# A change to a kernel

A Trainium2 kernel in raw Bass. Each change is traced through the code before it is run; then its result is given, and at the end why.

## The inputs

The reference program's inputs, by name, type and shape:

~~~text
x: float32 [8, 256, 128]
ctx_768: float32 [8, 512, 96]
mask_BxS2_bf1: bool [8, 512]
g_xattn: float32 [4]
g_ffn: float32 [4]
L0_xattn_Wq: float32 [128, 128]
L0_xattn_bq: float32 [128]
L0_xattn_Wk: float32 [96, 128]
L0_xattn_bk: float32 [128]
L0_xattn_Wv: float32 [96, 128]
L0_xattn_bv: float32 [128]
L0_xattn_Wo: float32 [128, 128]
L0_xattn_bo: float32 [128]
L0_ffn_W_exp: float32 [128, 512]
L0_ffn_b_exp: float32 [512]
L0_ffn_up_weights: float32 [9, 256, 2, 2]
L0_ffn_up_bias: float32 [512]
L0_ffn_down_weights: float32 [9, 256, 2, 2]
L0_ffn_W_con: float32 [512, 128]
L0_ffn_b_con: float32 [128]
L0_ffn_down_bias: float32 [128]
L1_xattn_Wq: float32 [128, 1024]
L1_xattn_Wk: float32 [96, 1024]
L1_xattn_Wv: float32 [96, 1024]
L1_xattn_Wo: float32 [1024, 128]
L1_xattn_bo: float32 [128]
L1_xattn_q_down: float32 [128, 32]
L1_xattn_q_up: float32 [32, 1024]
L1_xattn_q_alpha: float32 [1]
L1_xattn_k_down: float32 [96, 32]
L1_xattn_k_up: float32 [32, 1024]
L1_xattn_k_alpha: float32 [1]
L1_xattn_v_down: float32 [96, 32]
L1_xattn_v_up: float32 [32, 1024]
L1_xattn_v_alpha: float32 [1]
L1_xattn_o_down: float32 [1024, 32]
L1_xattn_o_up: float32 [32, 128]
L1_xattn_o_alpha: float32 [1]
L1_xattn_Wk_ipa: float32 [96, 1024]
L1_xattn_Wv_ipa: float32 [96, 1024]
L1_ffn_w_router: float32 [128, 8]
L1_ffn_w_up: float32 [7, 128, 512]
L1_ffn_w_gate: float32 [7, 128, 512]
L1_ffn_w_down: float32 [7, 512, 128]
L1_ffn_ws_up: float32 [128, 512]
L1_ffn_ws_gate: float32 [128, 512]
L1_ffn_ws_down: float32 [512, 128]
L2_xattn_Wq: float32 [128, 1024]
L2_xattn_Wk: float32 [96, 1024]
L2_xattn_Wv: float32 [96, 1024]
L2_xattn_Wo: float32 [1024, 128]
L2_xattn_bo: float32 [128]
L2_ffn_col_emb: float32 [16, 128]
L2_ffn_gate_w1: float32 [128, 64]
L2_ffn_gate_b1: float32 [64]
L2_ffn_gate_w2: float32 [64, 16]
L2_ffn_gate_b2: float32 [16]
L2_ffn_W_cols: float32 [16, 128, 32]
L2_ffn_b_cols: float32 [16, 32]
L2_ffn_proj_w: float32 [512, 128]
L2_ffn_proj_b: float32 [128]
L2_ffn_ln_g: float32 [128]
L2_ffn_ln_b: float32 [128]
L3_xattn_Wq: float32 [128, 128]
L3_xattn_Wk: float32 [96, 128]
L3_xattn_Wv: float32 [96, 128]
L3_xattn_Wo: float32 [128, 128]
L3_ffn_Wr: float32 [128, 8]
L3_ffn_br: float32 [8]
L3_ffn_W_up: float32 [4, 128, 341]
L3_ffn_b_up: float32 [4, 341]
L3_ffn_W_down: float32 [8, 341, 128]
L3_ffn_b_down: float32 [8, 128]
~~~

## The kernel

This version passes the check below. Parts that the changes do not touch are left out, as marked.

~~~python
from contextlib import ExitStack
import numpy as np
import concourse.bass as bass
from concourse import mybir
ALU = mybir.AluOpType
ACT = mybir.ActivationFunctionType
AXX = mybir.AxisListType.X
F32 = mybir.dt.float32
F16 = mybir.dt.float16
BF16 = mybir.dt.bfloat16
U8 = mybir.dt.uint8
U32 = mybir.dt.uint32
I32 = mybir.dt.int32
P = 128
B, SQ, D = 8, 256, 128
SK, DC = 512, 96
QT = SQ // P
KC = SK // P
NT = B * QT
HEADS = 16
# ... lines 21 to 24 left out
IPA = 4
RANK = 32
HIDE_ROW, HIDE_KEY = 30000.0, -30000.0
W_SCALE = 64.0
# ... lines 29 to 31 left out
def alloc(nc, ctx, name):
    def sb(n, shape, dt=F32):
        return ctx.enter_context(nc.sbuf_tensor(f"{name}_{n}", shape, dt))
    def ps(n, shape, dt=F32):
        return ctx.enter_context(nc.psum_tensor(f"{name}_{n}", shape, dt))
    def sem(n):
        SEMAPHORES.append(nc.alloc_semaphore(f"{name}_{n}"))
        return SEMAPHORES[-1]
    return sb, ps, sem
# ... lines 41 to 44 left out
    return ap[b] if isinstance(b, int) else ap[bass.ds(b, 1)].rearrange("a p n -> (a p) n")
LEAD = 10
# ... lines 47 to 52 stand in the diff
        self.opening_fill, self.lead_fill, self.step_fill = opening_fill, lead_fill, step_fill
        self.name, self.clip, self.bias, self.mask, self.out_bias, self.gate = name, clip, bias, mask, out_bias, gate
        self.dh = D // HEADS
        self.scale = self.dh ** -0.5
        self.shift_k = MASK_K if mask else 1.0
        self.turns = {}
        for key in self.bank_order():
# ... lines 60 to 66 stand in the diff
            out += {0: [("XT", b + 2)], 3: [("Q", b + 2)], 12: [("K", b + 2)], 14: [("V", b + 2)]}.get(h, [])
        if 1 <= b <= B:
# ... lines 69 to 75 stand in the diff
        out = self.opening()
        for n in self.steps():
            out += self.bank_uses(n)
        return out
    def filled(self, n):
# ... lines 81 to 101 stand in the diff
        kst = [sb(f"kst{i}", [P, NG, SK], F16) for i in range(3)]
        qst = [sb(f"qst{i}", [P, NG, SQ], F16) for i in range(3)]
# ... lines 104 to 109 left out
        r_sum, r_rows = sb("r_sum", [P, 4 * HEADS]), sb("r_rows", [P, QT, 2, P])
        row_ps = [ps(f"row_ps{i}", [P, QT, SK]) for i in range(2)]
# ... lines 112 to 120 stand in the diff
        rows_ready, max_ready = sem("rows_ready"), sem("max_ready")
        parts_step, parts_ready = sem("parts_step"), sem("parts_ready")
# ... lines 123 to 135 left out
        loads = [(wk[0:DC, :], dram["Wk"]), (wv[0:DC, :], dram["Wv"])]
# ... lines 137 to 140 left out
        if sh.out_bias:
            loads.append((bo[:, :], dram["bo"].unsqueeze(0)))
        @block.sync
        def _(sp):
            def load_ctx(p):
# ... lines 146 to 152 stand in the diff
                    sp.wait_ge(k_stacked, 16 * p)
                for s, part in enumerate((k_hi, k_lo, k_hi)):
                    sp.dma_start(rows[s], part[:, :]).then_inc(k_written, 16)
# ... lines 156 to 188 stand in the diff
                if p >= 1:
                    full(pool, ("XT", p - 1))
                for t in range(QT):
                    at = p * QT + t
                    ins = pool.tensor_scalar(xn[:, t, :], x_res[:, at, :], mv[:, at, 0:1], rstd[:, at:at + 1],
                                             ALU.subtract, ALU.mult)
                ins.then_inc(xn_ready, 1)
            def split_max(k):
                raw, kept, out = neg_max[k % 4][:, :, :], kept_max[:, :, :], shift_parts[k % 2]
                first, second = (out[:, :, :, 25 + i].rearrange("p t h -> p h t") for i in range(2))
# ... lines 199 to 207 left out
                else:
                    pool.tensor_scalar(first, raw, 1.0 / sh.shift_k, None, ALU.mult)
                    pool.tensor_scalar(kept, raw, 1.0 / sh.shift_k, None, ALU.mult).then_inc(parts_step, 1)
# ... lines 211 to 216 stand in the diff
            pool.wait_ge(zeroed, 1)
            for v in vst:
                sums = v[:, :, :, 2 * sh.dh:2 * sh.dh + 2].rearrange("p c (s i j) w -> p (c s) i j w", s=2, i=2)
                for i in range(2):
# ... lines 221 to 229 stand in the diff
                    split_max((n + 5) // HG)
                if h == 12 and 2 <= b + 3 < B:
                    normalise(b + 3)
# ... lines 233 to 237 left out
                if folding and n >= HEADS:
                    for _ in range(1 if n % 3 == 0 else 2):
# ... lines 240 to 242 left out
                        elif rows_done < folding.row_ops:
                            folding.row_op(pool, rows_done)
                            rows_done += 1
            if folding:
# ... lines 247 to 252 stand in the diff
                if name == "XT":
                    act.copy(xnT[:, :], bank[:, 0:SQ]).then_inc(bank_free, 1)
                elif name == "Q":
                    if p:
                        act.wait_ge(q_written, 48 * p)
                    act.activation(q_hi[:, :], bank[:, 0:SQ], ACT.Identity, bias=bq[:, 0:1]).then_inc(q_hi_ready, 1)
# ... lines 259 to 262 left out
                elif name == "V":
                    if p >= 3:
                        act.wait_ge(pv_ready, NG * (p - 2))
                    dst = vst[p % 3][:, :, :, :].rearrange("p c (s i j) w -> p (c s) i j w", s=2, i=2)
# ... lines 267 to 279 stand in the diff
                b, h = divmod(n, HEADS)
# ... lines 281 to 285 left out
                if 0 <= n < STEPS:
                    if n >= PROBS:
                        act.wait_ge(pv_ready, (n - PROBS) // HG + 1)
                    for half in range(2):
                        act.wait_ge(st_ready, 2 * n + half + 1)
                        act.activation(probs[n % PROBS][:, 2 * half:2 * half + 2, :], st_ps[half][:, :, :], ACT.Exp,
                                       scale=sh.scale).then_inc(exp_ready, 1)
# ... lines 293 to 298 left out
        def _(pe):
            def use(key):
# ... lines 301 to 303 left out
                if name == "XT":
                    pe.wait_ge(xn_ready, p + 1)
# ... lines 306 to 384 left out
            def keep_busy(r, count):
                for _ in range(count):
# ... lines 387 to 396 stand in the diff
                    pe.wait_ge(max_ready, min(n + LEAD - 1, STEPS))
                keep_busy(n + LEAD, sh.lead_fill if n < HG else sh.step_fill if n < STEPS and sh.filled(n) else 0)
# ... lines 399 to 410 left out
        def _(dve):
            def take(key):
# ... lines 413 to 425 left out
                elif name == "MT":
                    u = p // NG
                    dst = qst[u % 3][:, p % NG, :]
                    dve.tensor_tensor(dst, bank[:, :].bitcast(F16)[:, 0:SQ], dst, ALU.add).then_inc(bank_free, 1)
# ... lines 430 to 437 left out
                elif name == "OP":
                    x = x_res[:, p * QT:(p + 1) * QT, :]
                    dve.scalar_tensor_tensor(x, bank[:, 0:QT * D].rearrange("p (t n) -> p t n", t=QT),
                                             gates[:, sh.gate:sh.gate + 1], x, ALU.mult, ALU.add).then_inc(bank_free, 1)
            def measure(b):
# ... lines 443 to 447 left out
                for t in range(b * QT, (b + 1) * QT):
                    dve.bn_aggr(after[1][:, t, :], after[0][:, t, :])
            if sh.bias:
                for c in ctxb:
                    dve.memset(c[DC:DC + 1, :], 1.0)
            else:
                dve.memset(bq[:, :], 0.0)
# ... lines 455 to 471 stand in the diff
                    if r % HG == 0 and r >= 4 * HG:
# ... lines 473 to 486 left out
PAIRS = HEADS // 2
# ... lines 488 to 492 left out
class Wide:
    def __init__(self, name, ipa, gate):
        self.name, self.ipa, self.gate = name, ipa, gate
        self.scale = 64 ** -0.5
        self.keys = SK - IPA if ipa else SK
        self.turns, self.hi_turns = {}, {}
        for n in self.steps():
            for key in self.uses(n):
                self.turns[key] = len(self.turns)
                if key[0] in ("K", "Q", "XT"):
                    self.hi_turns[key] = len(self.hi_turns)
# ... lines 504 to 514 left out
        b, at = divmod(n, PAIRS)
# ... lines 516 to 521 left out
        if at in (3, 4) and b == B:
# ... lines 523 to 526 left out
def wide_attention(nc, sh, dram, res, const, ready):
    x_res, gates, after = res
    ident, identh, ones, eps = const
    ipa = sh.ipa
    with ExitStack() as ctx:
        sb, ps, sem = alloc(nc, ctx, sh.name)
        wo, gated_bo, tails, sel_sum, sel_r = ready.wo, ready.bo, ready.tails, ready.sel_sum, ready.sel_r
# ... lines 534 to 538 left out
        ctxb = [sb(f"ctxb{i}", [P, SK]) for i in range(2)]
        ctx_hi, ctx_lo = ([sb(f"ctx_{part}{i}", [P, SK], F16) for i in range(2)] for part in ("hi", "lo"))
        mv = ready.mv
        lnv, rstd = sb("lnv", [P, NT]), sb("rstd", [P, NT])
# ... lines 543 to 568 left out
        preset, g_written, g_loaded = sem("preset"), sem("g_written"), sem("g_loaded")
        ctx_loaded, ctx_step, ctx_ready = [sem(f"ctx_loaded{i}") for i in range(2)], sem("ctx_step"), sem("ctx_ready")
        rstd_ready, xn_ready = sem("rstd_ready"), sem("xn_ready")
# ... lines 572 to 593 left out
            def load_ctx(b):
                if b >= 2:
                    sp.wait_ge(ctx_ready, b - 1)
                sp.dma_start(ctxb[b % 2][0:DC, :], dram["ctxT"][b]).then_inc(ctx_loaded[b % 2], 16)
# ... lines 598 to 948 left out
            def normalise(b, t):
                if b and t == 0:
                    full(dve, ("XT", b - 1))
                at = b * QT + t
                ins = dve.tensor_scalar(xn[:, t, :], x_res[:, at, :], mv[:, at, 0:1], rstd[:, at:at + 1],
                                        ALU.subtract, ALU.mult)
                if t == QT - 1:
                    ins.then_inc(xn_ready, 1)
# ... lines 957 to 1039 left out
def layernorm_all(nc, name, x_res, xn, xnT, const, mv, loads, later=()):
    ident, _, _, _, _, eps = const
    with ExitStack() as ctx:
        sb, ps, sem = alloc(nc, ctx, name + "n")
        lnv, rstd = sb("lnv", [P, NT]), sb("rstd", [P, NT])
        turned = [ps(f"turned{i}", [P, 4, P]) for i in range(2)]
        loaded = sem("loaded")
        rstd_ready = sem("rstd_ready")
        xn_ready = sem("xn_ready")
# ... lines 1049 to 1090 left out
    def __init__(self, nc, ctx, name, w):
        sb, _, sem = alloc(nc, ctx, name)
        hidden, stages = self.hidden, self.stages
        self.w = w
        self.w_exp, self.w_conT, self.b_exp = sb("w_exp", [P, hidden]), sb("w_conT", [P, hidden]), sb("b_exp", [1, hidden])
        self.up_bias, self.rows = sb("up_bias", [1, hidden]), sb("rows", [P, 2, D])
        self.up, self.down = sb("up", [P, stages, 1024]), sb("down", [P, stages, 1024])
        self.t = sb("t", [P, 4, hidden // 2])
        self.t_row = sb("t_row", [1, 4, hidden // 2])
        self.loaded = sem("loaded")
        self.matrix_step, self.row_step = sem("matrix_step"), sem("row_step")
    def load(self, act):
        w = self.w
        loads = [(self.w_exp[:, :], w["W_exp"]), (self.w_conT[:, :], w["W_conT"]), (self.b_exp[:, :], w["b_exp"].unsqueeze(0)),
                 (self.up_bias[:, :], w["up_bias"].unsqueeze(0)), (self.rows[:, 0, :], w["b_con"].partition_broadcast(P)),
                 (self.rows[:, 1, :], w["down_bias"].partition_broadcast(P))]
        for dst, src in ((self.up, w["up_weights"]), (self.down, w["down_weights"])):
            for n in range(self.stages):
                loads.append((dst[:, n, :], src[n].rearrange("k o i -> (k o i)").partition_broadcast(P)))
        for dst, src in loads:
# ... lines 1111 to 1114 left out
        wv = w.rearrange("p (b s o i) -> p b s o i", s=n, o=2, i=2)
        first, second = divmod(which, 2)
# ... lines 1117 to 1127 left out
        ins = eng.tensor_tensor(v[:, :, second, :], part[2 * second], part[2 * second + 1], ALU.add)
# ... lines 1129 to 1131 left out
        k, which = divmod(k, 6)
# ... lines 1133 to 1141 left out
        n, which = divmod(k, 6)
# ... lines 1143 to 1146 left out
    def __init__(self, nc, ctx, name, dram, ipa):
        def sb(n, shape, dt=F32):
            return ctx.enter_context(nc.sbuf_tensor(f"{name}_{n}", shape, dt, side="right"))
        _, _, sem = alloc(nc, ctx, name)
        inner = HEADS * 64
        self.wo, self.bo = sb("wo", [P, PAIRS, D]), sb("bo", [P, D])
        self.wq_pair, self.wk_pair, self.wv_pair = ([sb(f"{n}_{part}", [P, inner], F16) for part in ("hi", "lo")]
                                                    for n in ("wq", "wk", "wv"))
        self.tails = [sb(f"tail{m}", [P, SK], F16) for m in range(2)]
        self.low_rows = sb("low_rows", [P, 1])
        self.sel_sum, self.sel_r = sb("sel_sum", [P, 4, 32]), sb("sel_r", [P, PAIRS, P], F16)
        self.stats, self.mv = sb("stats", [P, NT, 6]), sb("mv", [P, NT, 2])
        if ipa:
            self.ki, self.vi = sb("ki", [P, PAIRS, B * IPA]), sb("vi", [P, PAIRS, B * IPA])
            self.sel_w = sb("sel_w", [P, B, HEADS * IPA])
            self.g_all = sb("g_all", [B * IPA, HEADS, D])
        self.wq, self.wk, self.wv = (sb(n, [P, inner]) for n in ("wq", "wk", "wv"))
        self.loaded, self.split_hi, self.split_lo = sem("loaded"), sem("split_hi"), sem("split_lo")
        self.splits = ((self.wk_pair, self.wk, DC), (self.wq_pair, self.wq, P), (self.wv_pair, self.wv, DC))
        self.loads = [(self.wk[0:DC, :], dram["Wk"]), (self.wq[:, :], dram["Wq"]), (self.wv[0:DC, :], dram["Wv"]),
                      (self.wo[:, :, :], dram["Wo"].rearrange("(i p) n -> p i n", p=P)),
                      (self.tails[0][:, :], dram["tail"][0]), (self.tails[1][:, :], dram["tail"][1]),
                      (self.low_rows[:, :], dram["low_rows"]), (self.sel_sum[:, :, :], dram["sel_sum"]),
                      (self.sel_r[:, :, :], dram["sel_r"]), (self.bo[:, :], dram["bo"].partition_broadcast(P))]
# ... lines 1171 to 1179 left out
    def __init__(self, nc, ctx, name, dram, ready, ident):
        def sb(n, shape, dt=F32):
            return ctx.enter_context(nc.sbuf_tensor(f"{name}_{n}", shape, dt, side="right"))
        _, ps, sem = alloc(nc, ctx, name)
        inner = HEADS * 64
        self.ready, self.ident = ready, ident
        self.wki, self.wvi, self.wide = sb("wki", [P, inner]), sb("wvi", [P, inner]), sb("wide", [P, inner])
        self.wqT = sb("wqT", [P, PAIRS, D])
        self.small, self.alpha = sb("small", [P, D]), sb("alpha", [P, 4])
        self.ctx_ipa = sb("ctx_ipa", [P, B, IPA])
        self.ps = [ps(f"ps{i}", [P, 512]) for i in range(4)]
        self.rows = {n: slice(RANK * i, RANK * (i + 1)) for i, n in enumerate("qkvo")}
        self.first, self.second, self.scaled = sem("first"), sem("second"), sem("scaled")
        self.product, self.merged, self.setup_pe, self.setup_sb = (
            sem(n) for n in ("product", "merged", "setup_pe", "setup_sb"))
        self.first_loads, self.second_loads = ready.loads[0:2], ready.loads[2:]
        for n in "kqvo":
            loads = [(self.wide[self.rows[n], :], dram["o_downT" if n == "o" else f"{n}_up"]),
                     (self.small[self.rows[n], 0:D if n in "qo" else DC], dram["o_up" if n == "o" else f"{n}_downT"])]
            if n in "kq":
                self.first_loads = self.first_loads + loads
            else:
                self.second_loads = self.second_loads + loads
        self.first_loads = self.first_loads + [(self.alpha[:, i:i + 1], dram[f"{n}_alpha"].partition_broadcast(P))
                                               for i, n in enumerate("qkvo")]
        self.second_loads = self.second_loads + [
            (self.wki[0:DC, :], dram["Wk_ipa"]), (self.wvi[0:DC, :], dram["Wv_ipa"]),
            (self.ctx_ipa[0:DC, :, :], dram["ctxT"].rearrange("b c n -> c b n")[:, :, SK - IPA:SK])]
    def issue(self, sp):
        for dst, src in self.first_loads:
            sp.dma_start(dst, src).then_inc(self.first, 16)
        for dst, src in self.second_loads:
            sp.dma_start(dst, src).then_inc(self.second, 16)
# ... lines 1213 to 1217 left out
        at = 2 * (k % 2)
# ... lines 1219 to 1250 left out
        at = 0 if second else 2
# ... lines 1252 to 1265 left out
        at = 2 * (k % 2)
# ... lines 1267 to 1292 left out
        at = 0 if second else 2
# ... lines 1294 to 1297 left out
    ident, _, _, _, ones, eps = const
    chunks, hidden = NT // 4, 512
    with ExitStack() as ctx:
        sb, ps, sem = alloc(nc, ctx, name)
        merge = Merge(nc, ctx, name + "w", ahead_dram, ahead, ident)
        stats, mv, lnv, rstd = sb("stats", [P, NT, 6]), sb("mv", [P, NT, 2]), sb("lnv", [P, NT]), sb("rstd", [P, NT])
        xn, x_hi, x_lo = sb("xn", [P, NT, D]), sb("x_hi", [P, NT * P], F16), sb("x_lo", [P, NT * P], F16)
        w_hi, w_lo = sb("w_hi", [P, hidden], F16), sb("w_lo", [P, hidden], F16)
        w_con, bias = sb("w_con", [P, 4, D]), sb("bias", [P, 4])
# ... lines 1307 to 1311 left out
        stats_ready, rstd_ready, xn_ready = sem("stats_ready"), sem("rstd_ready"), sem("xn_ready")
        turned, hi_ready, lo_ready = sem("turned"), sem("hi_ready"), sem("lo_ready")
        w_step, w_ready, row_step, shifted = sem("w_step"), sem("w_ready"), sem("row_step"), sem("shifted")
        up_ready, hid_ready, y_ready, y_taken = sem("up_ready"), sem("hid_ready"), sem("y_ready"), sem("y_taken")
# ... lines 1316 to 1336 left out
                def keep_busy(count):
                    for _ in range(count):
                        pe.matmul(up_ps[0][:, :], dense[:, 0:P], dense[:, :], start=True, stop=True)
# ... lines 1340 to 1438 left out
                def normalise(k):
                    for t in range(4 * k, 4 * k + 4):
                        ins = dve.tensor_scalar(xn[:, t, :], x_res[:, t, :], mv[:, t, 0:1], rstd[:, t:t + 1], ALU.subtract, ALU.mult)
                    ins.then_inc(xn_ready, 1)
# ... lines 1443 to 1495 left out
    def __init__(self):
        shared = [("shared", t) for t in range(NT)]
        self.jobs = shared[:AHEAD] + [("routed", i) for i in range(TILES)] + shared[AHEAD:]
        self.step_of = {job: s for s, job in enumerate(self.jobs)}
# ... lines 1500 to 1503 left out
def expert_ffn(nc, name, x_res, gates, const, io, coming, w):
    ident, ones = const[0], const[4]
    hidden = 512
    sh = Routed()
    jobs, steps = sh.jobs, len(sh.jobs)
    with ExitStack() as ctx:
        sb, ps, sem = alloc(nc, ctx, name)
# ... lines 1511 to 1515 left out
        wr, iota, before = sb("wr", [P, 8]), sb("iota", [P, 8]), sb("before", [P, P])
# ... lines 1517 to 1527 left out
        with ExitStack() as c2:
# ... lines 1529 to 1557 left out
            with nc.Block() as block:
# ... lines 1559 to 1664 left out
                    def split(n):
                        act.activation(wg_hi[:, n, :], wg[:, n, :], ACT.Copy, scale=W_SCALE)
                        act.activation(wu_hi[:, n, :], wu[:, n, :], ACT.Copy, scale=W_SCALE).then_inc(w_hi_ready, 1)
# ... lines 1668 to 1699 left out
                def _(dve):
                    def over_experts(a):
                        return a[:, :].unsqueeze(2).broadcast_to([P, NT, 8])
                    def split(n, k):
                        dve.wait_ge(w_hi_ready, k)
                        for src, hi, lo in ((wg, wg_hi, wg_lo), (wu, wu_hi, wu_lo)):
                            ins = dve.scalar_tensor_tensor(lo[:, n, :], src[:, n, :], W_SCALE, hi[:, n, :], ALU.mult, ALU.subtract)
                        ins.then_inc(w_ready, 1)
# ... lines 1708 to 1786 left out
                    for s in range(steps + 2):
                        if 2 <= s < steps:
                            hidden_values(s)
                        ahead = sh.routed_at(s + 2)
                        if ahead is not None:
                            dve.wait_ge(xt_hi_ready, ahead + 1)
# ... lines 1793 to 1804 left out
                    for k in range(4):
                        dve.wait_ge(got[k], 16 * 4)
                        for t in range(4 * k, 4 * k + 4):
                            dve.scalar_tensor_tensor(x_res[:, t, :], yg[:, t, :], w_tok[:, t:t + 1], x_res[:, t, :],
                                                     ALU.mult, ALU.add).then_inc(summed, 1)
                        for t in range(4 * k, 4 * k + 4):
                            dve.wait_ge(summed, t + 1)
                            ins = dve.bn_stats(coming.stats[:, t, :], x_res[:, t, :])
                        ins.then_inc(next_stats, 1)
# ... lines 1814 to 1820 stand in the diff
    half = NT // 2
    with ExitStack() as ctx:
        sb, ps, sem = alloc(nc, ctx, name)
        identh = io["identh"]
        col_emb, ce2, ce_s = sb("col_emb", [cols, D]), sb("ce2", [cols, D]), sb("ce_s", [cols, D])
# ... lines 1826 to 1831 left out
        proj_w, proj_b = sb("proj_w", [P, 4, D]), sb("proj_b", [P, D])
        ln_g, ln_b, iota = sb("ln_g", [P, D]), sb("ln_b", [P, D]), sb("iota", [P, cols])
        mv, lnv, rstd = io["mv"], sb("lnv", [P, NT]), sb("rstd", [P, NT])
# ... lines 1835 to 1837 left out
        gl, th, lg, z, eq, at, d, tz, num, den = (sb(n, [P, half, cols]) for n in (
            "gl", "th", "lg", "z", "eq", "at", "d", "tz", "num", "den"))
        top, first, total, p_top = sb("top", [P, half]), sb("first", [P, half]), sb("total", [P, half]), sb("p_top", [P, NT])
# ... lines 1841 to 1844 left out
        stats2, mv2, lnv2, rstd2 = sb("stats2", [P, NT, 6]), sb("mv2", [P, NT, 2]), sb("lnv2", [P, NT]), sb("rstd2", [P, NT])
# ... lines 1846 to 1850 left out
        ce_step, ce_ready, rstd_ready, rows_ready = (
            sem(n) for n in ("ce_step", "ce_ready", "rstd_ready", "rows_ready"))
        w_step, w1_ready, w_ready = sem("w_step"), sem("w1_ready"), sem("w_ready")
        xn_ready, turned, hi_ready, lo_ready = sem("xn_ready"), sem("turned"), sem("hi_ready"), sem("lo_ready")
        hg_ready, hg_taken, routed, act_route, choice = (
            sem(n) for n in ("hg_ready", "hg_taken", "routed", "act_route", "choice"))
        masked, mask_taken, up_ready, hid_ready = sem("masked"), sem("mask_taken"), sem("up_ready"), sem("hid_ready")
# ... lines 1858 to 1863 stand in the diff
            def _(sp):
                for dst, src in ((col_emb[:, :], w["col_emb"]), (w1[:, :], w["gate_w1"]), (b1[:, :], w["gate_b1"].unsqueeze(1)),
                                 (w2[:, :], w["gate_w2"]), (b2[:, :], w["gate_b2"].partition_broadcast(P)),
                                 (iota[:, :], io["c_iota16"])):
                    sp.dma_start(dst, src).then_inc(early, 16)
                for dst, src in ((w_cols[:, :].rearrange("p (c n) -> p c n", c=cols), w["W_cols"].rearrange("c p n -> p c n")),
                                 (b_cols[:, :], w["b_colsT"]),
                                 (expand[:, :, :], io["c_expand"]),
                                 (proj_w[:, :, :], w["proj_w"].rearrange("(c p) n -> p c n", p=P)),
# ... lines 1873 to 1878 stand in the diff
                pool.tensor_scalar(w1[:, :], w1[:, :], W_SCALE, None, ALU.mult).then_inc(w1_ready, 1)
# ... lines 1880 to 1885 left out
                pool.tensor_scalar(ln_b[:, :], ln_b[:, :], gates[:, 6:7], None, ALU.mult).then_inc(gain_ready, 1)
# ... lines 1887 to 1889 left out
                for k in range(chunks):
                    four = [P, 4, D]
                    pool.wait_ge(xn_ready, k + 1)
                    pool.tensor_tensor(xb[:, 4 * k:4 * k + 4, :], xn[:, 4 * k:4 * k + 4, :],
                                       proj_b[:, :].unsqueeze(1).broadcast_to(four), ALU.add).then_inc(xb_ready, 1)
                for k in range(chunks):
                    x = x_res[:, 4 * k:4 * k + 4, :]
                    pool.tensor_tensor(x, x, ln_b[:, :].unsqueeze(1).broadcast_to(four), ALU.add).then_inc(shifted, 1)
            @block.tensor
            def _(pe):
                def turn(k):
                    pe.wait_ge(xn_ready, k + 1)
# ... lines 1902 to 1963 left out
                def keep_busy(count):
                    for _ in range(count):
                        pe.matmul(up_ps[0][:, :], dense[:, 0:P], dense[:, :], start=True, stop=True)
# ... lines 1967 to 1993 left out
                for k in range(chunks):
                    if k == 1:
                        turn_mask(1)
                    for i in range(4):
# ... lines 1998 to 2003 stand in the diff
                    act.wait_ge(turned, k + 1)
# ... lines 2005 to 2011 left out
                def gate_value(h):
                    act.wait_ge(choice, HALF_STEPS * h + 1)
                    act.activation(th[:, :, :], gl[:, :, :], ACT.Tanh, scale=0.5).then_inc(act_route, 1)
                def distance(h):
                    act.wait_ge(choice, HALF_STEPS * h + 6)
                    act.activation(tz[:, :, :], d[:, :, :], ACT.Tanh, scale=0.5).then_inc(act_route, 1)
                def take_mask(h):
                    act.wait_ge(masked, h + 1)
                    act.activation(mask_T[h][:, :], mask_ps[:, :].bitcast(F16)[0:cols, :], ACT.Copy, scale=W_SCALE).then_inc(mask_taken, 1)
                def hidden_values(k, c):
# ... lines 2022 to 2025 left out
                    act.activation(hid[k % 2][c][:, :], up_ps[n % 2][:, :], ACT.Gelu, bias=b_cols[:, c:c + 1], scale=1.0 / W_SCALE)\
                       .then_inc(hid_ready, 1)
                act.wait_ge(early, 16 * 6)
                act.activation(w1_hi[:, :], w1[:, :], ACT.Copy, scale=W_SCALE).then_inc(w_step, 1)
                act.wait_ge(ce_step, 2)
                act.activation(ce_ln[:, :], ce_n[:, :], ACT.Ln).then_inc(ce_step, 1)
# ... lines 2032 to 2038 left out
                act.activation(norm_r[:, :], ln2[:, :], ACT.Exp, scale=-0.5).then_inc(rows_ready, 1)
# ... lines 2040 to 2046 left out
                act.activation(w_hi[:, :], w_cols[:, :], ACT.Copy, scale=W_SCALE).then_inc(w_step, 1)
# ... lines 2048 to 2062 left out
                for k in range(2, chunks):
                    for c in range(4):
                        hidden_values(k, c)
                act.wait_ge(y_step, 2 * chunks)
# ... lines 2067 to 2072 stand in the diff
                    return a.unsqueeze(2).broadcast_to([P, of, cols])
                def normalise(k):
                    for t in range(4 * k, 4 * k + 4):
                        ins = dve.tensor_scalar(xn[:, t, :], x_res[:, t, :], mv[:, t, 0:1], rstd[:, t:t + 1], ALU.subtract, ALU.mult)
                    ins.then_inc(xn_ready, 1)
# ... lines 2078 to 2082 left out
                def choose(h):
                    done = HALF_STEPS * h
                    tiles = slice(half * h, half * (h + 1))
# ... lines 2086 to 2088 left out
                    dve.tensor_tensor(lg[:, :, :], route_ps[h][:, 1, :, :], over(xn_r[:, tiles]), ALU.mult).then_inc(choice, 1)
                    dve.wait_ge(choice, done + 2)
                    dve.wait_ge(act_route, 2 * h + 1)
                    dve.scalar_tensor_tensor(z[:, :, :], th[:, :, :], 0.5, lg[:, :, :], ALU.mult, ALU.add).then_inc(choice, 1)
# ... lines 2093 to 2106 left out
                def weigh(h):
                    done = HALF_STEPS * h
                    tiles = slice(half * h, half * (h + 1))
# ... lines 2110 to 2156 left out
                dve.tensor_scalar(ce_s[:, :], col_emb[:, :], ce_r[:, 0:1], None, ALU.mult).then_inc(ce_step, 1)
# ... lines 2158 to 2177 left out
                dve.wait_ge(last, 2)
                dve.wait_ge(centred, chunks)
# ... lines 2180 to 2186 stand in the diff
    chosen = NT * P // experts
    rounds, tries = 10, 7
    spans = [(0, P), (P, P), (2 * P, width - 2 * P)]
    with ExitStack() as ctx:
        sb, ps, sem = alloc(nc, ctx, name)
# ... lines 2192 to 2196 left out
        same, before, masks = sb("same", [P, P]), sb("before", [P, P]), sb("masks", [P, rounds * tries], U32)
# ... lines 2198 to 2202 left out
        loaded, wu_loaded, wd_loaded = sem("loaded"), sem("wu_loaded"), sem("wd_loaded")
        rows_stored, out_stored = sem("rows_stored"), sem("out_stored")
        loads = [(wr[:, :], w["Wr"], loaded), (br[:, :], w["br"].partition_broadcast(P), loaded), (same[:, :], io["c_same"], loaded),
# ... lines 2206 to 2208 left out
        for c, (at, n) in enumerate(spans):
# ... lines 2210 to 2337 left out
        with ExitStack() as c2:
# ... lines 2339 to 2353 left out
            with nc.Block() as block:
# ... lines 2355 to 2447 left out
                def _(act):
# ... lines 2449 to 2453 left out
                    def hidden_values(g):
                        for c, (_, n) in enumerate(spans):
# ... lines 2456 to 2459 left out
                            act.activation(mid[g % 2][c][0:n, :], up_ps[k % 2][0:n, :], ACT.Silu, bias=bu[0:n, c, g:g + 1],
                                           scale=1.0 / W_SCALE).then_inc(mid_ready, 1)
# ... lines 2462 to 2509 left out
def program(nc, io, layers):
    SEMAPHORES.clear()
    with ExitStack() as ctx:
        sb, ps, sem = alloc(nc, ctx, "top")
        x_res = sb("x_res", [P, NT, D])
        gates = sb("gates", [P, 8])
        gates_in = sb("gates_in", [P, 8])
        ident, bsel, ones = sb("ident", [P, P]), sb("bsel", [P, P]), sb("ones", [P, SK])
        identb, identh = sb("identb", [P, P], BF16), sb("identh", [P, P], F16)
        cvec, eps = sb("cvec", [P, 2]), sb("eps", [P, 1])
        mask_in, mask_f = sb("mask_in", [B, SK], U8), sb("mask_f", [B, SK])
        mask_h = sb("mask_h", [B, SK], F16)
        dense = sb("dense", [P, SK], F16)
        zeros = sb("zeros", [P, D])
        after = sb("stats", [P, NT, 6]), sb("mv", [P, NT, 2])
        loaded, ready, stored = sem("loaded"), sem("ready"), sem("stored")
        mask_rows = io["scratch_mask"]
        zeroed, slots_cleared = sem("zeroed"), sem("slots_cleared")
        io = io | {"slots_cleared": slots_cleared, "mv": after[1]}
        with nc.Block() as block:
# ... lines 2530 to 2555 left out
            def _(dve):
                dve.memset(ones[:, :], 1.0)
                dve.memset(dense[:, :], 1.0)
                dve.memset(zeros[:, :], 0.0).then_inc(zeroed, 1)
                dve.memset(eps[:, :], EPS)
                dve.wait_ge(loaded, 7 * 16)
# ... lines 2562 to 2565 left out
        const = (ident, identb, cvec, bsel, ones, eps)
        def weights(prefix, names):
            return {n: io[f"{prefix}_{n}"] for n in names}
        def narrow_io(layer):
            return weights(f"{layer}_xattn", "Wq Wk Wv Wo_rows".split()) | {
                "ctxT": io["ctxT"], "sel": io["c_sel"], "k_scr": io[f"scratch_{layer}x_k"],
                "q_scr": io[f"scratch_{layer}x_q"]}
# ... lines 2573 to 2577 left out
        l2_io = wide_io | {"tail": io["c_tail"]} | weights("L2_xattn", wide_names)
        early = ExitStack()
        with ExitStack() as c2:
            folding = Butterflies(nc, c2, "L0w", weights("L0_ffn", "W_exp b_exp up_weights up_bias down_weights W_conT b_con "
# ... lines 2582 to 2588 stand in the diff
                ahead = WideWeights(nc, early, "L1w", l1_io, True)
                butterfly_ffn(nc, "L0f", x_res, gates, const, folding, ahead, l1_io, dense)
        if 2 in layers:
            wide_attention(nc, Wide("L1x", ipa=True, gate=1), l1_io, (x_res, gates, after), (ident, identh, ones, eps), ahead)
        early.close()
        if 3 in layers:
            ahead = WideWeights(nc, early, "L2w", l2_io, False)
            expert_ffn(nc, "L1f", x_res, gates, const, io, ahead,
                       weights("L1_ffn", "w_router w_up w_gate w_down ws_up ws_gate ws_down".split()))
        nc.clear_and_free_semaphores(SEMAPHORES)
        SEMAPHORES.clear()
        nc.all_engine_barrier()
# ... lines 2601 to 2613 stand in the diff
def constants():
    row = np.arange(P)
# ... lines 2616 to 2632 left out
    sel = np.zeros((P, HEADS), np.float32)
# ... lines 2634 to 2661 left out
def kernel(**inputs):
# ... lines 2663 to 2679 left out
    io = {n: nc.dram_tensor(f"in_{n}", a.shape, mybir.dt.from_np(a.dtype), kind="ExternalInput").ap()
          for n, a in arrays.items()}
    io["scratch_mask"] = nc.dram_tensor("scratch_mask", (B, SK), F16).ap()
    io["x_slots"] = nc.dram_tensor("x_slots", (TILES * P + NT * P, D), F32).ap()
    io["y_slots"] = nc.dram_tensor("y_slots", (TILES * P + 1, D), F32).ap()
    io["xn_rows"] = nc.dram_tensor("xn_rows", (NT * P, D), F32).ap()
    io["scratch_r"] = nc.dram_tensor("scratch_r", (HEADS, SQ), F32).ap()
    io["scratch_g"] = nc.dram_tensor("scratch_g", (64, B, D), F32).ap()
    for name in ("L0x", "L3x"):
        io[f"scratch_{name}_k"] = nc.dram_tensor(f"scratch_{name}_k", (32 * HEADS, SK), F16).ap()
        io[f"scratch_{name}_q"] = nc.dram_tensor(f"scratch_{name}_q", (32 * HEADS, SQ), F16).ap()
    io["out"] = nc.dram_tensor("out_x", (B, SQ, D), F32, kind="ExternalOutput").ap()
# ... lines 2692 to 2694 left out
~~~

## The check

Each version is built for the chip and then run in the instruction-level simulator with its race detector on. The run must end, and the outputs must be finite and agree with the reference within bounds. A version can fail by a data race, a semaphore race, a deadlock, NaN or inf, wrong values, a read of memory that it has not written, or a refusal by the build. The simulator fills memory that was never written with NaN and refuses most reads of bytes that still belong to an earlier tile.

## Change 1, to the kernel above

~~~diff
--- before.py
+++ after.py
@@ -47,6 +47,7 @@
 STEPS = B * HEADS
 PROBS = 8
 CLIP_ROOM = 75.0
+LEAD_USES = {-10: [("V", 0)], -9: [("XT", 1)], -8: [("K", 1)], -7: [("Q", 1)], -6: [("V", 1)]}
 class Narrow:
     def __init__(self, name, clip, bias, mask, out_bias, gate, opening_fill, lead_fill, step_fill, fill_always):
         self.fill_always = fill_always
@@ -60,7 +61,7 @@
             self.turns[key] = len(self.turns)
     def bank_uses(self, n):
         b, h = divmod(n, HEADS)
-        out = []
+        out = LEAD_USES.get(n, [])[:]
         if h % 4 == 1 and 0 <= (n + 3) // HG < STEPS // HG:
             out.append(("MT", (n + 3) // HG))
         if 0 <= n and b + 2 < B:
@@ -69,7 +70,7 @@
             out += {6: [("S", b - 1)], 8: [("R", b - 1)], 10: [("OP", b - 1)]}.get(h, [])
         return out
     def opening(self):
-        return [("K", 0), ("XT", 0), ("Q", 0), ("XT", 1), ("V", 0), ("K", 1), ("Q", 1), ("V", 1)]
+        return [("K", 0), ("XT", 0), ("Q", 0)]
     def steps(self):
         return range(-LEAD, STEPS + 12)
     def bank_order(self):
@@ -81,21 +82,46 @@
         return self.fill_always or not self.bank_uses(n - 1)
     def dve_caps(self, n):
         return True
-def narrow_attention(nc, sh, dram, res, const, folding=None):
+class NarrowAhead:
+    tiles = 2 * QT
+    def __init__(self, nc, ctx, name, dram):
+        def sb(n, shape, dt=F32):
+            return ctx.enter_context(nc.sbuf_tensor(f"{name}_{n}", shape, dt, side="right"))
+        _, _, sem = alloc(nc, ctx, name)
+        self.wq, self.wk, self.wv, self.wo = sb("wq", [P, D]), sb("wk", [P, D]), sb("wv", [P, D]), sb("wo", [P, 2, D])
+        self.sel, self.ctxb = sb("sel", [P, HEADS]), [sb(f"ctxb{i}", [P, SK]) for i in range(2)]
+        self.stats, self.mv = sb("stats", [P, NT, 6]), sb("mv", [P, NT, 2])
+        self.lnv, self.rstd = sb("lnv", [P, NT]), sb("rstd", [P, NT])
+        self.loaded, self.ctx_loaded = sem("loaded"), [sem(f"ctx_loaded{i}") for i in range(2)]
+        self.loads = [(self.wk[0:DC, :], dram["Wk"]), (self.wv[0:DC, :], dram["Wv"]), (self.wq[:, :], dram["Wq"]),
+                      (self.wo[:, :, :], dram["Wo_rows"]), (self.sel[:, :], dram["sel"])]
+        self.ctxT = dram["ctxT"]
+    def issue(self, sp):
+        for dst, src in self.loads:
+            sp.dma_start(dst, src).then_inc(self.loaded, 16)
+        for p in range(2):
+            sp.dma_start(self.ctxb[p][0:DC, :], self.ctxT[p]).then_inc(self.ctx_loaded[p], 16)
+def narrow_attention(nc, sh, dram, res, const, folding=None, ahead=None):
     x_res, gates, after = res
     ident, identh, ones, eps, dense = const
     clip, mask = sh.clip, sh.mask
     rk = DC + 1 if sh.bias else DC
     with ExitStack() as ctx:
         sb, ps, sem = alloc(nc, ctx, sh.name)
-        wq, wk, wv = sb("wq", [P, D]), sb("wk", [P, D]), sb("wv", [P, D])
-        wo = sb("wo", [P, 2, D])
         bq = sb("bq", [P, 1])
         bo = sb("bo", [1, D]) if sh.out_bias else None
-        sel = sb("sel", [P, HEADS])
-        ctxb = [sb(f"ctxb{i}", [P, SK]) for i in range(2)]
-        stats, mv = sb("stats", [P, NT, 6]), sb("mv", [P, NT, 2])
-        lnv, rstd = sb("lnv", [P, NT]), sb("rstd", [P, NT])
+        if ahead:
+            wq, wk, wv, wo, sel, ctxb = ahead.wq, ahead.wk, ahead.wv, ahead.wo, ahead.sel, ahead.ctxb
+            stats, mv, lnv, rstd = ahead.stats, ahead.mv, ahead.lnv, ahead.rstd
+        else:
+            wq, wk, wv = sb("wq", [P, D]), sb("wk", [P, D]), sb("wv", [P, D])
+            wo = sb("wo", [P, 2, D])
+            sel = sb("sel", [P, HEADS])
+            ctxb = [sb(f"ctxb{i}", [P, SK]) for i in range(2)]
+            stats, mv = sb("stats", [P, NT, 6]), sb("mv", [P, NT, 2])
+            lnv, rstd = sb("lnv", [P, NT]), sb("rstd", [P, NT])
+        tiles = range(ahead.tiles if ahead else 0, NT)
+        rest = slice(tiles.start, NT)
         xn, xnT = sb("xn", [P, QT, D]), sb("xnT", [P, SQ])
         k_hi, k_lo = sb("k_hi", [P, SK], F16), sb("k_lo", [P, SK], F16)
         q_hi, q_lo = sb("q_hi", [P, SQ], F16), sb("q_lo", [P, SQ], F16)
@@ -112,9 +138,13 @@
         st_ps = [ps(f"st_ps{i}", [P, KC // 2, SQ]) for i in range(2)]
         u_ps = ps("u_ps", [P, 2, SQ])
         bank = ps("bank", [P, 512])
-        loaded, preset, stats_ready, rstd_ready = sem("loaded"), sem("preset"), sem("stats_ready"), sem("rstd_ready")
+        preset, stats_ready, rstd_ready = sem("preset"), sem("stats_ready"), sem("rstd_ready")
         zeroed = sem("zeroed")
-        ctx_loaded, xn_ready = [sem(f"ctx_loaded{i}") for i in range(2)], sem("xn_ready")
+        if ahead:
+            loaded, ctx_loaded = ahead.loaded, ahead.ctx_loaded
+        else:
+            loaded, ctx_loaded = sem("loaded"), [sem(f"ctx_loaded{i}") for i in range(2)]
+        xn_ready = sem("xn_ready")
         bank_full, bank_free = sem("bank_full"), sem("bank_free")
         q_hi_ready, q_written, q_stacked = sem("q_hi_ready"), sem("q_written"), sem("q_stacked")
         k_hi_ready, k_written, k_stacked = sem("k_hi_ready"), sem("k_written"), sem("k_stacked")
@@ -146,7 +176,7 @@
                 if p >= 2:
                     full(sp, ("V", p - 2))
                 sp.dma_start(ctxb[p % 2][0:DC, :], dram["ctxT"][p]).then_inc(ctx_loaded[p % 2], 16)
-            def stack_k(p):
+            def write_k(p):
                 rows = k_scr.rearrange("(h s d) n -> s h d n", h=HEADS, s=4)
                 been_read(sp, ("K", p))
                 if p:
@@ -156,33 +186,39 @@
                 if mask:
                     sp.dma_start(rows[3][:, 0, :], dram["mask_rows"][p].unsqueeze(0).broadcast_to([HEADS, SK]))\
                       .then_inc(k_written, 16)
+            def load_k(p):
                 sp.wait_ge(k_written, 16 * k_writes * (p + 1))
                 if p >= 3:
                     sp.wait_ge(st_ready, 2 * HEADS * (p - 2))
                 sp.dma_start(kst[p % 3][:, :, :], k_scr.rearrange("(g p) n -> p g n", g=NG)).then_inc(k_stacked, 16)
-            def stack_q(p):
+            def write_q(p):
                 rows = q_scr.rearrange("(h s d) n -> s h d n", h=HEADS, s=4)
                 been_read(sp, ("Q", p))
                 if p:
                     sp.wait_ge(q_stacked, 16 * p)
                 for s, part in enumerate((q_hi, q_hi, q_lo)):
                     sp.dma_start(rows[s], part[:, :]).then_inc(q_written, 16)
+            def load_q(p):
                 sp.wait_ge(q_written, 48 * (p + 1))
                 if p >= 3:
                     sp.wait_ge(st_ready, 2 * HEADS * (p - 2))
                 sp.dma_start(qst[p % 3][:, :, :], q_scr.rearrange("(g p) n -> p g n", g=NG)).then_inc(q_stacked, 16)
-            load_ctx(0)
-            for dst, src in loads:
-                sp.dma_start(dst, src).then_inc(loaded, 16)
-            load_ctx(1)
-            stack_k(0)
-            stack_q(0)
-            stack_k(1)
-            stack_q(1)
+            if not ahead:
+                load_ctx(0)
+                for dst, src in loads:
+                    sp.dma_start(dst, src).then_inc(loaded, 16)
+                load_ctx(1)
+            for p in range(2):
+                write_k(p)
+                write_q(p)
+                load_k(p)
+                load_q(p)
             for p in range(2, B):
                 load_ctx(p)
-                stack_q(p)
-                stack_k(p)
+                write_q(p)
+                load_q(p)
+                write_k(p)
+                load_k(p)
         @block.gpsimd
         def _(pool):
             def normalise(p):
@@ -211,6 +247,8 @@
                 pool.wait_ge(parts_step, k + 1)
                 pool.tensor_tensor(second, kept, first, ALU.subtract).then_inc(parts_ready, 1)
             folded = rows_done = 0
+            if ahead:
+                normalise(0)
             for v in vst:
                 ins = pool.memset(v[:, :, :, :], 0.0)
             ins.then_inc(zeroed, 1)
@@ -221,9 +259,12 @@
                     ins = pool.memset(sums[:, :, i, :, i], 1.0)
             ins.then_inc(preset, 1)
             pool.wait_ge(preset, 2)
+            if ahead:
+                normalise(1)
             pool.wait_ge(rstd_ready, 2)
-            normalise(0)
-            normalise(1)
+            if not ahead:
+                normalise(0)
+                normalise(1)
             for n in sh.steps():
                 b, h = divmod(n, HEADS)
                 if n % 4 == 3 and 0 <= (n + 5) // HG < STEPS // HG:
@@ -247,6 +288,11 @@
                 assert folded == folding.matrix_ops and rows_done == folding.row_ops
         @block.scalar
         def _(act):
+            def scales():
+                act.wait_ge(stats_ready, 2)
+                act.activation(lnv[:, rest], mv[:, rest, 1], ACT.Ln, bias=eps[:, 0:1]).then_inc(rstd_ready, 1)
+                act.wait_ge(rstd_ready, 1)
+                act.activation(rstd[:, rest], lnv[:, rest], ACT.Exp, scale=-0.5).then_inc(rstd_ready, 1)
             def take(key):
                 full(act, key)
                 name, p = key
@@ -267,13 +313,15 @@
                     src = bank[:, :].rearrange("p (c i j d) -> p c i j d", c=2 * KC, i=2, j=HG)
                     act.copy(dst[:, :, 0, :, 0:sh.dh], src[:, :, 0])
                     act.copy(dst[:, :, 1, :, sh.dh:2 * sh.dh], src[:, :, 1]).then_inc(bank_free, 1)
-            act.wait_ge(stats_ready, 2)
-            act.activation(lnv[:, :], mv[:, :, 1], ACT.Ln, bias=eps[:, 0:1]).then_inc(rstd_ready, 1)
-            act.wait_ge(rstd_ready, 1)
-            act.activation(rstd[:, :], lnv[:, :], ACT.Exp, scale=-0.5).then_inc(rstd_ready, 1)
-            act.wait_ge(preset, 2)
+            if not ahead:
+                scales()
+            if not sh.bias:
+                act.wait_ge(preset, 1)
             for key in sh.opening():
                 take(key)
+            if ahead:
+                scales()
+            act.wait_ge(preset, 2)
             if folding:
                 folding.load(act)
             for n in sh.steps():
@@ -387,10 +435,11 @@
                     pe.matmul(row_ps[r % 2][:, 0, :], dense[:, 0:P], dense[:, :], start=True, stop=True)
             keep_busy(1, sh.opening_fill[0])
             pe.wait_ge(loaded, 16 * len(loads))
-            pe.wait_ge(preset, 2)
-            for key in sh.opening():
+            if sh.bias:
+                pe.wait_ge(preset, 2)
+            for at, key in enumerate(sh.opening()):
                 use(key)
-                keep_busy(1, sh.opening_fill[1])
+                keep_busy(1, sh.opening_fill[1 + at])
             for n in sh.steps():
                 b, h = divmod(n, HEADS)
                 if n + LEAD >= 2:
@@ -455,17 +504,22 @@
             for part in shift_parts:
                 ins = dve.memset(part[:, :, :, :], 0.0)
             ins.then_inc(preset, 1)
-            for t in range(NT):
-                ins = dve.bn_stats(stats[:, t, :], x_res[:, t, :])
-            ins.then_inc(stats_ready, 1)
-            dve.wait_ge(stats_ready, 1)
-            for t in range(NT):
-                ins = dve.bn_aggr(mv[:, t, :], stats[:, t, :])
-            ins.then_inc(stats_ready, 1)
+            def statistics():
+                for t in tiles:
+                    ins = dve.bn_stats(stats[:, t, :], x_res[:, t, :])
+                ins.then_inc(stats_ready, 1)
+                dve.wait_ge(stats_ready, 1)
+                for t in tiles:
+                    ins = dve.bn_aggr(mv[:, t, :], stats[:, t, :])
+                ins.then_inc(stats_ready, 1)
+            if not ahead:
+                statistics()
             dve.wait_ge(loaded, 16 * len(loads))
             for key in sh.opening():
                 if key[0] in ("Q", "K"):
                     take(key)
+            if ahead:
+                statistics()
             for n in sh.steps():
                 r = n + LEAD
                 if r < STEPS:
@@ -1814,7 +1868,7 @@
                         dve.wait_ge(next_stats, k + 1)
                         for t in range(4 * k, 4 * k + 4):
                             dve.bn_aggr(coming.mv[:, t, :], coming.stats[:, t, :])
-def column_ffn(nc, name, x_res, gates, const, io, w, dense):
+def column_ffn(nc, name, x_res, gates, const, io, w, dense, ahead):
     ident, _, _, _, ones, eps = const
     cols, neurons, gate_dim = 16, 32, 64
     hidden, chunks = cols * neurons, NT // 4
@@ -1858,6 +1912,7 @@
         gain_ready, xb_ready, shifted = sem("gain_ready"), sem("xb_ready"), sem("shifted")
         y_ready, y_taken, y_step, last = sem("y_ready"), sem("y_taken"), sem("y_step"), sem("last")
         weighed, centred = sem("weighed"), sem("centred")
+        next_rows, next_rstd = sem("next_rows"), sem("next_rstd")
         HALF_STEPS = 14
         with nc.Block() as block:
             @block.sync
@@ -1873,6 +1928,7 @@
                                  (proj_b[:, :], w["proj_b"].partition_broadcast(P)),
                                  (ln_g[:, :], w["ln_g"].partition_broadcast(P)), (ln_b[:, :], w["ln_b"].partition_broadcast(P))):
                     sp.dma_start(dst, src).then_inc(late, 16)
+                ahead.issue(sp)
             @block.gpsimd
             def _(pool):
                 pool.wait_ge(w_step, 1)
@@ -1998,6 +2054,8 @@
                         if k + 1 < chunks:
                             up(k + 1, i)
                         down(k, i)
+                pe.wait_ge(hid_ready, 4 * chunks)
+                keep_busy(24)
             @block.scalar
             def _(act):
                 def upper(k):
@@ -2067,6 +2125,11 @@
                 act.activation(lnv2[:, :], mv2[:, :, 1], ACT.Ln, bias=eps[:, 0:1]).then_inc(last, 1)
                 act.wait_ge(last, 1)
                 act.activation(rstd2[:, :], lnv2[:, :], ACT.Exp, scale=-0.5).then_inc(last, 1)
+                first = slice(0, ahead.tiles)
+                act.wait_ge(next_rows, 3)
+                act.activation(ahead.lnv[:, first], ahead.mv[:, first, 1], ACT.Ln, bias=eps[:, 0:1]).then_inc(next_rstd, 1)
+                act.wait_ge(next_rstd, 1)
+                act.activation(ahead.rstd[:, first], ahead.lnv[:, first], ACT.Exp, scale=-0.5)
             @block.vector
             def _(dve):
                 def over(a, of=half):
@@ -2180,7 +2243,17 @@
                 for t in range(NT):
                     if t % 4 == 0:
                         dve.wait_ge(shifted, t // 4 + 1)
-                    dve.scalar_tensor_tensor(x_res[:, t, :], u[:, t, :], rstd2[:, t:t + 1], x_res[:, t, :], ALU.mult, ALU.add)
+                    ins = dve.scalar_tensor_tensor(x_res[:, t, :], u[:, t, :], rstd2[:, t:t + 1], x_res[:, t, :], ALU.mult, ALU.add)
+                    if t == ahead.tiles - 1:
+                        ins.then_inc(next_rows, 1)
+                        dve.wait_ge(next_rows, 1)
+                        for i in range(ahead.tiles):
+                            ins = dve.bn_stats(ahead.stats[:, i, :], x_res[:, i, :])
+                        ins.then_inc(next_rows, 1)
+                        dve.wait_ge(next_rows, 2)
+                        for i in range(ahead.tiles):
+                            ins = dve.bn_aggr(ahead.mv[:, i, :], ahead.stats[:, i, :])
+                        ins.then_inc(next_rows, 1)
 def choice_ffn(nc, name, x_res, gates, const, io, w):
     ident, _, _, _, ones, _ = const
     experts, groups, width = 8, 4, 341
@@ -2582,7 +2655,7 @@
                                                          "down_bias".split()))
             if 0 in layers:
                 narrow_attention(nc, Narrow("L0x", clip=True, bias=True, mask=False, out_bias=True, gate=0,
-                                             opening_fill=(24, 6), lead_fill=2, step_fill=2, fill_always=True),
+                                             opening_fill=(24, 6, 6, 16), lead_fill=2, step_fill=2, fill_always=True),
                                  narrow_io("L0") | weights("L0_xattn", "bq bk bv bo".split()), (x_res, gates, None),
                                  (ident, identh, ones, eps, dense), folding)
             if 1 in layers:
@@ -2601,13 +2674,17 @@
         if 4 in layers:
             wide_attention(nc, Wide("L2x", ipa=False, gate=2), l2_io, (x_res, gates, after), (ident, identh, ones, eps), ahead)
         early.close()
+        l3_io = narrow_io("L3") | {"mask_rows": mask_rows}
+        third = ExitStack()
+        ahead = NarrowAhead(nc, third, "L3w", l3_io)
         if 5 in layers:
             column_ffn(nc, "L2f", x_res, gates, const, io | {"identh": identh},
-                       weights("L2_ffn", "col_emb gate_w1 gate_b1 gate_w2 gate_b2 W_cols b_colsT proj_w proj_b ln_g ln_b".split()), dense)
+                       weights("L2_ffn", "col_emb gate_w1 gate_b1 gate_w2 gate_b2 W_cols b_colsT proj_w proj_b ln_g ln_b".split()), dense, ahead)
         if 6 in layers:
             narrow_attention(nc, Narrow("L3x", clip=False, bias=False, mask=True, out_bias=False, gate=3,
-                                         opening_fill=(24, 6), lead_fill=3, step_fill=1, fill_always=False),
-                             narrow_io("L3") | {"mask_rows": mask_rows}, (x_res, gates, after), (ident, identh, ones, eps, dense))
+                                         opening_fill=(0, 6, 6, 16), lead_fill=3, step_fill=1, fill_always=False),
+                             l3_io, (x_res, gates, after), (ident, identh, ones, eps, dense), ahead=ahead)
+        third.close()
         if 7 in layers:
             choice_ffn(nc, "L3f", x_res, gates, const, io,
                        weights("L3_ffn", "Wr br W_up b_upT W_down b_down".split()))
~~~

### Trace

1. Hunks in the diff's order.
 - `LEAD_USES`, `bank_uses`, `opening`: V0, XT1, K1, Q1, V1 move from the opening to n = -10..-6. This touches `bank` and its turn order.
 - `NarrowAhead`: right-side weights, `ctxb`, `stats`, `mv`, `lnv`, `rstd`, and the semaphores `loaded` and `ctx_loaded`.
 - `narrow_attention` head: these names come from `ahead`; adds `tiles` and `rest`.
 - sync: `stack_k`/`stack_q` become write and load halves; the loads are skipped with `ahead`.
 - gpsimd: with `ahead`, `normalise(0)` precedes the `vst` memsets, and `normalise(1)` precedes the `rstd_ready` wait.
 - scalar: `scales()`, placed late with `ahead`; `preset` waits of 1 (no bias) and 2.
 - tensor: `preset` wait only with bias; fill indexed per key.
 - vector: `statistics()`, placed late with `ahead`.
 - `column_ffn`: issues the ahead loads, statistics of tiles 0..3, their rstd, and 24 filler matmuls.
 - `program`: fill tuples, allocation and closing of `third`.

2. Bank order. Does a use come after something that depends on it? The opening is K0, XT0, Q0, then V0 (-10), XT1 (-9), K1 (-8), Q1 (-7), V1 (-6). For MT, n = -3 gives h = 13, 13 % 4 = 1. Taking HG = 4 from the `h % 4` tests, (n+3)//HG = 0, so MT 0 comes at -3, after Q0. At n = -7, h = 9 gives -4//4 = -1, so none. Batch 1 begins at row r = 16, that is n = 6, and K1 and Q1 are in the bank by -7. The steps' inner order is left out, but no cycle shows: PE at -8 has r = 2 and waits for `max_ready` 1, which needs only row 0.

3. SP queue. It runs write_k(0), write_q(0), load_k(0), load_q(0), then the same for 1. `load_k(0)` waits for the k_written total of its own writes. `write_q(0)` needs Q0, which is in the opening on both sides. `write_k(1)` waits for `k_stacked` 16 and K1 read, and row 0 does not need it. For p = 2 the order remains Q, then K, matching uses at h = 3 and 12. No circular wait appears.

4. The late `scales()` in L3. Can GpSimd block the scalar opening? Pool's first `normalise(0)` has no wait for p = 0 and reads `mv` and `rstd` of tiles 0 and 1, written in the previous layer. `normalise(1)` reads tiles 2 and 3 after `full(pool, ("XT", 0))`. PE gets `xn_ready` 1 from the first and can do XT0. Act finishes K0, XT0, Q0, then waits for `stats_ready` 2, which DVE gives after its K0 and Q0 takes. Pool's `rstd_ready` 2 follows, before `normalise(2)` at n = -4 touches tiles 4 and 5. These waits progress.

5. The previous layer's new chain. At t = 3 DVE attaches `next_rows` to the x_res write and waits for 1; it then runs bn_stats on tiles 0..3, waits for 2, runs bn_aggr and increments to 3. Act waits for 3, writes lnv, waits for `next_rstd` 1, writes rstd. Each wait is on increments of one engine in sequence. The Ln-to-Exp dependency on one engine is semaphored, as the Trainium skill's VectorE page asks of same-engine read-after-write. The last Exp carries no increment; its consumer is in a later Block, and the Block's end is not printed. The local `first = slice(...)` shadows the tensor `first` only inside act's function; no printed act line uses that tensor.

6. Filler `keep_busy(24)` writes `up_ps[0]`. Its wait `hid_ready` 4*chunks means every Gelu read of `up_ps` is finished, since the increment sits on the Gelu. No bank collision between the PE and ScalarE arises there.

7. Operands taken from `ahead`: `ahead.loads` has five entries (wk, wv, wq, wo, sel). The count `len(loads)` rests partly on left-out lines; L3 without biases plainly needs the same five. `ctxb` 0 and 1 are issued with their own `ctx_loaded`, and `load_ctx` resumes at p = 2. The added right-side buffers are about 9 KiB per partition (ctxb 4096, wq/wk/wv 1536, wo 1024, sel 64, two copies of small statistics); the column layer's total cannot be formed from the printed lines.

8. `preset`. Who increments it? DVE: `for part in shift_parts: ins = dve.memset(...)`, then `ins.then_inc(preset, 1)`. Pool: after the `sums` memsets, `ins.then_inc(preset, 1)`. That is two engines, one each, which is why the removed lines and the remaining ones wait for 2. The new line is
 `if not sh.bias: act.wait_ge(preset, 1)`.
 L3 has `bias=False`, so this wait is emitted there. Value 1 is reached by whichever engine comes first.

9. Does anything order the two increments in L3? Pool's stream before its increment is `normalise(0)` (no wait), `vst` memsets, `pool.wait_ge(zeroed, 1)` on its own increment, sums memsets. None depends on DVE in this block. DVE's printed stream before its increment is `dve.memset(bq[:, :], 0.0)` and the shift_parts memsets; none waits on pool, and pool's `wait_ge(preset, 2)` comes after its own increment. So the two are unordered, and the wait can be met by pool's increment while `bq`, the buffer it is meant to protect, has not been zeroed.

10. Is the damage data or only the semaphore? The reader on Activation is `act.activation(q_hi..., bias=bq[:, 0:1])`, during Q0. Before Q0, the bank passes through K0, and DVE takes K0 too (`if key[0] in ("Q", "K"): take(key)`), after its memsets. PE reuses the bank only once K0 has been released; the releasing lines are left out, but probably DVE's low-part read is the last. Then `bq` is ordered through the bank, with no stale value. That does not repair the wait itself: `preset >= 1` can still be satisfied by either of two concurrent increments.

11. Other `preset` waits: act's later wait for 2, pool's wait for 2, and in L0 PE's wait for 2 need both increments, so they are unambiguous. L0 skips the wait for 1, since `bias=True`.

12. Weighing. The layers before L3 show no fault, and the bank reordering, the SP split and the ahead statistics close. The wait in step 8 is ambiguous on every schedule, because two unordered engines each add 1 and it asks for 1. A data race on `bq` is a weaker possibility, as the bank chain likely orders it; space is the unformed risk. The forecast is that the race detector reports a semaphore race on L3's `preset`.

Verdict before the run: it fails with a semaphore race (chance of passing: 10 in 100).

### Result

The version failed with a semaphore race.

~~~text
SemaphoreRace: Pool (I-26576) increments semaphore 178:L3x_preset from 1 to 2 and is not ordered after Activation (I-26824)'s wait for it >= 1, which can be met by DVE (I-29847) (incremented it to 1) and also by this update: on hardware the wait may pass after either.
~~~

## Trying a fix

Steps 8 and 9 of the trace found this: the message's Activation wait is the new `act.wait_ge(preset, 1)` in L3x, and the DVE and Pool updates of `preset` are unordered. A repair must put Pool's increment after DVE's, so the first count always covers `bq`; no semaphore need be added.

~~~diff
--- before.py
+++ after.py
@@ -254,4 +254,5 @@
             ins.then_inc(zeroed, 1)
             pool.wait_ge(zeroed, 1)
+            pool.wait_ge(preset, 1)
             for v in vst:
                 sums = v[:, :, :, 2 * sh.dh:2 * sh.dh + 2].rearrange("p c (s i j) w -> p (c s) i j w", s=2, i=2)
~~~

Pool now passes the new wait only on DVE's increment, since its own comes later. Its increment is therefore ordered after the one that Activation's wait counts, which is safe for a wait for at least 1. DVE's printed instructions before its increment wait for nothing, so no deadlock appears. No buffer or semaphore total changes. The main risk is a second fault behind the first, in left-out lines or in the late statistics, which the stopped run could not show. Chance of passing: 84 in 100.

The patched version passed the check.

The run confirms that the order from DVE to Pool removes the race on `preset`; the patched version was not run on a chip. The patch cures the fault with more order than needed: Pool's `sums` memsets now wait for DVE's `shift_parts` memsets, in L0x too, which has no wait for 1, so that overlap is given up. A separate semaphore, incremented by the `bq` memset and awaited by Activation, would keep it; so it is not true that a repair "must put Pool's increment after DVE's".

## Why change 1 failed

The rule is that an increment which a wait for at least a count did not count is safe when it is ordered after the wait, or after the increments that the wait counted. Here it was ordered after neither. Before the change Activation waited for 2, which needs both increments, so nothing was left uncounted.

Harm on a chip is unclear. After Pool's increment alone the wait no longer protects `bq`, but K0's passage through the bank, which DVE handles after its memsets, likely orders the read; the releasing lines are left out.

The trace in hindsight. Steps 8 and 9 decided it, and they hold.

Step 7 is false: "about 9 KiB per partition (... two copies of small statistics)". `NarrowAhead` makes one copy: 4096 + 1536 + 1024 + 64 + 640 = 7360 bytes, about 7.2 KiB.

Step 7's count of `loads` and step 10's bank chain rested on left-out lines; step 10 said "probably". The patched version passed with the same allocations and the same moved bank uses, which settles the space doubt of step 12 for the build. That pass does not prove that the bank chain protects `bq`, since DVE's increment, which follows the `bq` memset, now orders it directly; the chain without that order was not tested alone.

To carry over. When a wait's threshold is lowered on a semaphore that several engines increment, list the incrementers and check whether an unordered one can meet the new value. If only one producer's data is needed, see whether that producer has a semaphore of its own, or whether each of the other increments is ordered after its increment or after the wait.
